# A change to a kernel

A Trainium2 kernel in raw Bass. Each change is traced through the code before it is run; then its result is given, and at the end why.

## The inputs

From the reference program:

~~~python
kernel_name = 'mk_xattn_ffn_d1_seqx_r8_2a81ad'
~~~

The reference program's inputs, by name, type and shape:

~~~text
x: float32 [128, 64, 128]
ctx_1024: float32 [128, 64, 128]
L0_xattn_Wq: float32 [128, 128]
L0_xattn_bq: float32 [128]
L0_xattn_Wk: float32 [128, 128]
L0_xattn_bk: float32 [128]
L0_xattn_Wv: float32 [128, 128]
L0_xattn_bv: float32 [128]
L0_ffn_W_router: float32 [8, 128]
L0_ffn_b_router: float32 [8]
L0_ffn_experts_inter: float32 [8, 128, 512]
L0_ffn_experts_out: float32 [8, 512, 128]
~~~

## The kernel

This version passes the check below. Parts that the changes do not touch are left out, as marked.

~~~python
import concourse.bass as bass
from concourse import mybir
from contextlib import ExitStack
F32 = mybir.dt.float32
F32R = mybir.dt.float32r
BF16 = mybir.dt.bfloat16
I32 = mybir.dt.int32
U32 = mybir.dt.uint32
ALU = mybir.AluOpType
ACT = mybir.ActivationFunctionType
AX = mybir.AxisListType
P = 128
BATCHES, SEQ, D = 128, 64, 128
HEADS, HD = 16, 8
EXPERTS, INNER, TOP_K = 8, 512, 2
TOKENS = BATCHES * SEQ
CAPACITY = -(-TOKENS * 5 // (EXPERTS * 4))
TILES = TOKENS // P
G = 4
CHUNKS = TILES // G
TOK = G * P
SLOTS = EXPERTS * CAPACITY
SLOT_TILES = CAPACITY // P
ROW_GATE, ROW_TOKEN, ROW = D, D + EXPERTS, D + EXPERTS + 8
PARTS = ROW // 16
NO_SLOT = 16384
LN_EPS, L2_EPS = 1e-5, 1e-12
RING = 6
ROWS_RING = 8
PLACES_RING = 4
IT = INNER // P
UNITS = [(0, 1), (1, 1)] + [(c, 2) for c in range(2, CHUNKS, 2)]
LAST = len(UNITS) - 1
DUO = 2 * G
UNASKED = SLOT_TILES * EXPERTS // TOP_K * 9 // 8
POOL_SUMS = (2, 3)
PAIR = 2
GROUPS = SLOT_TILES // PAIR
ALL_GROUPS = EXPERTS * GROUPS
PG = PAIR * P
STEPS = range(-1, CHUNKS + 3)
def valid(chunk):
    return 0 <= chunk < CHUNKS
def after(engine, sem, number):
    if number >= 0:
        engine.wait_ge(sem, number + 1)
def unit_of(chunk):
    return chunk if chunk < 2 else chunk // 2 + 1
def scatters(u):
    return UNITS[u][1] * G * TOP_K
def unasked(u):
    return min(max(UNASKED - UNITS[u][0] * G, 0) * TOP_K, scatters(u))
def may_be_full(u):
    return unasked(u) < scatters(u)
def first_half(s):
    return next((u for u, (first, number) in enumerate(UNITS) if first + number + 1 == s), None)
def second_half(s):
    return first_half(s - 1)
def tiles(u):
    first, number = UNITS[u]
    return slice(first % 2 * G, first % 2 * G + number * G)
class Local:
    def __init__(self, engine, sem):
        self.engine, self.sem, self.count, self.named = engine, sem, 0, {}
    def add(self, instruction, name=None):
        instruction.then_inc(self.sem, 1)
        self.count += 1
        self.named[name] = self.count
    def wait(self, name=None):
        self.engine.wait_ge(self.sem, self.named[name] if name else self.count)
def build(nc, x, ctx_t, wq_t, bq, wkv_t, bkv, wr_t, br, w_in, w_out, out, slots):
    with ExitStack() as stack:
        def sb(name, shape, dt=F32):
            return stack.enter_context(nc.sbuf_tensor(name, shape, dt))
        def sem(name):
            return stack.enter_context(nc.semaphore(name))
# ... lines 77 to 91 left out
        before = sb("before", [P, P], BF16)
# ... lines 93 to 142 left out
        wo_lo = sb("wo_lo", [P, 2, IT * D], F32R)
        xg = sb("xg", [P, 2, SLOT_TILES, ROW])
        gate = sb("gate", [P, 2, SLOT_TILES])
        filled = sb("filled", [P, EXPERTS, SLOT_TILES], U32)
        token = sb("token", [P, EXPERTS, SLOT_TILES], I32)
        xgt_hi = sb("xgt_hi", [P, 2, PG], F32R)
        xgt_lo = sb("xgt_lo", [P, 2, PG], F32R)
        hid_hi = sb("hid_hi", [P, 2, IT * PG], F32R)
        hid_lo = sb("hid_lo", [P, 2, IT * PG], F32R)
        yt = sb("yt", [P, 2, PG])
        y_sb = sb("y_sb", [P, 2, SLOT_TILES, D])
        ps0, ps1, ps2, ps3 = [stack.enter_context(nc.psum_tensor(f"ps{i}", [P, 1024], F32)) for i in range(4)]
        ps_kv = ps0[:, :].rearrange("p (g a d) -> p g a d", g=G, a=2)
        ps_state = ps1[:, :].rearrange("p (h g d) -> p h g d", h=2, g=G)
        ps_t, ps_q = ps2[:, 0:512], ps2[:, 512:1024]
        ps_o = ps3[:, 0:512].rearrange("p (g d) -> p g d", g=G)
        ps_logit = ps3[:, 512:512 + DUO * EXPERTS].rearrange("p (g e) -> p g e", g=DUO)
        ps_rank = ps3[:, 768:768 + DUO * EXPERTS].rearrange("p (g e) -> p g e", g=DUO)
        ps_last = ps3[:, 896:896 + EXPERTS]
        ps_count = ps3[:, 912:912 + EXPERTS]
        HALF = IT * PG // 2
        def output_at(i):
            return 0 if i == 1 else i - 2 if i > 2 else -1
        def turned(t):
            e, g = t // GROUPS, t % GROUPS
            u = e * (GROUPS + 1) + g + (g >= 2)
            return ps2[:, 512 * (u % 2):512 * (u % 2) + PG]
        def centred(e):
            return (ps0, ps1, ps2)[min(e, 2)][:, 0:INNER]
# ... lines 172 to 200 left out
        wi_centred, weights_high, weights_low = map(sem, ("wi_centred", "weights_high", "weights_low"))
        gates_made = sem("gates_made")
        rows_added = [sem(f"rows_added{b}") for b in range(2)]
        group_turned, xgt_high, xgt_low, up_done, hid_high, hid_low = map(
            sem, ("group_turned", "xgt_high", "xgt_low", "up_done", "hid_high", "hid_low"))
        yt_made, y_turned, down_done, y_made = map(sem, ("yt_made", "y_turned", "down_done", "y_made"))
        up_half, high_half, low_half = map(sem, ("up_half", "high_half", "low_half"))
        x_q = x.rearrange("(q p k g) d -> q p k g d", p=P, k=2, g=G)
        out_q = out[0:TOKENS, :].rearrange("(q p k g) r -> q p k g r", p=P, k=2, g=G)
        out_parts = out.rearrange("n (q w) -> (n q) w", q=PARTS)
        slots_e = slots.rearrange("(e p j) r -> e p j r", e=EXPERTS, p=P)
        def norms_of(s):
            return slice(0 if valid(s + 1) else 1, 2 if valid(s - 2) else 1)
        block = stack.enter_context(nc.Block())
        @block.sync
        def _(sp):
            def load(u):
                first, number = UNITS[u]
                last, b = first + number - 1, first % RING
                if last >= RING:
                    after(sp, x1_made, last - RING)
                    after(sp, kv_projected, last - RING)
                if u > 0:
                    sp.dma_start(x_sb[:, b:b + number], x_q[first // 2][:, first % 2:first % 2 + number]) \
                        .then_inc(x_loaded[u], 16)
                sp.dma_start(ct_sb[:, b:b + number, :], ctx_t[:, first * TOK:(first + number) * TOK]
                             .rearrange("d (k t) -> d k t", k=number)).then_inc(ct_loaded[u], 16)
            def store(u):
                if u is None:
                    return
                first, number = UNITS[u]
                b = first % ROWS_RING
                after(sp, place_ready, u)
                sp.dma_start(out_q[first // 2][:, first % 2:first % 2 + number], rows[:, b:b + number]) \
                    .then_inc(x1_stored[u], 16)
            def load_weights(e):
                par = e % 2
                sp.dma_start(wi_sb[:, par, :], w_in[e]).then_inc(weights_loaded[par], 16)
                sp.dma_start(wo_sb[:, par, :].rearrange("p (t h) -> p t h", t=IT),
                             w_out[e].rearrange("p (t h) -> p t h", t=IT)).then_inc(weights_loaded[par], 16)
            def load_slots(e):
                par = e % 2
                sp.dma_start(xg[:, par, 0:PAIR, :], slots_e[e][:, 0:PAIR, :]).then_inc(xg_begun[par], 16)
                sp.dma_start(xg[:, par, PAIR:SLOT_TILES, :], slots_e[e][:, PAIR:SLOT_TILES, :]) \
                    .then_inc(xg_loaded[par], 16)
            sp.dma_start(bkv_sb[:, :], bkv.rearrange("(a d) -> a d", a=1).broadcast_to([P, 2 * D])) \
# ... lines 247 to 266 left out
            for e in range(2, EXPERTS):
                sp.wait_ge(weights_low, 2 * (e - 2) + 2)
                load_weights(e)
                after(sp, group_turned, (e - 2) * GROUPS + GROUPS - 1)
                after(sp, gates_made, e - 2)
                sp.wait_ge(rows_added[e % 2], 16 * SLOT_TILES * (e // 2))
                load_slots(e)
        @block.gpsimd
        def _(pool):
# ... lines 276 to 290 left out
            def sum_squares(s):
                squares = sq[:, :, :, :].rearrange("p g a (h i) -> p (g a h) i", i=HD)
                sums_of = ss[:, :, :, :].rearrange("p g a h -> p (g a h)")
                after(pool, kv_squared, s)
                order.add(pool.tensor_tensor(fours[:, :, :], squares[:, :, 0:4], squares[:, :, 4:8], ALU.add))
                order.wait()
                order.add(pool.tensor_tensor(twos[:, :, :], fours[:, :, 0:2], fours[:, :, 2:4], ALU.add))
                order.wait()
                after(pool, kv_rooted, s - 1)
                order.add(pool.tensor_tensor(sums_of, twos[:, :, 0], twos[:, :, 1], ALU.add))
                order.wait()
                pool.tensor_scalar(sums_of, sums_of, L2_EPS * L2_EPS, None, ALU.max).then_inc(norms_ready, 1)
# ... lines 303 to 310 left out
            order.add(pool.affine_select(out=ident[:, :], in_=ident[:, :], compare_op=ALU.not_equal, fill=1.0,
                                         base=0, pattern=[[-1, P]], channel_multiplier=1))
            pool.affine_select(out=centre[:, :], in_=centre[:, :], compare_op=ALU.not_equal, fill=1.0 - 1.0 / D,
                               base=0, pattern=[[-1, P]], channel_multiplier=1)
            order.add(pool.affine_select(out=head_mask[:, :], in_=head_mask[:, :], compare_op=ALU.is_ge, fill=0.0,
                                         base=0, pattern=[[-HD, HEADS], [0, HD]], channel_multiplier=1))
            order.wait()
            pool.affine_select(out=head_mask[:, :], in_=head_mask[:, :], compare_op=ALU.is_ge, fill=0.0,
                               base=HD - 1, pattern=[[HD, HEADS], [0, HD]], channel_multiplier=-1)
            pool.affine_select(out=before[:, :], in_=before[:, :], compare_op=ALU.is_gt, fill=0.0,
                               base=0, pattern=[[1, P]], channel_multiplier=-1)
            pool.drain().then_inc(consts_made, 2)
            pool.iota(iota8[:, :], pattern=[[1, EXPERTS]], base=0, channel_multiplier=0,
                      allow_small_or_imprecise_dtypes=True)
            pool.iota(slot_no[:, :], pattern=[[1, SLOT_TILES]], base=0, channel_multiplier=SLOT_TILES,
                      allow_small_or_imprecise_dtypes=True)
            pool.iota(token_no[:, :], pattern=[[DUO * P * PARTS, TILES // DUO], [PARTS, DUO]], base=0,
                      channel_multiplier=DUO * PARTS)
            pool.iota(token[:, :, :], pattern=[[0, EXPERTS], [0, SLOT_TILES]], base=TOKENS * PARTS,
                      channel_multiplier=PARTS)
            pool.memset(zeros[:, :], 0.0)
            pool.memset(rows[:, :, :, ROW_TOKEN + 1:ROW], 0.0)
            pool.drain().then_inc(pads_cleared, 1)
            split_biases()
            for s in POOL_SUMS:
                sum_squares(s)
            def keep_pace(u, pair):
                c = sum(UNITS[u]) + 1
                if pair == 1 and valid(c):
                    after(pool, x1_made, c)
                if pair == 2 and valid(c + 2):
                    after(pool, q_projected, c + 2)
                if pair == 3 and valid(c + 3):
                    after(pool, kv_projected, c + 3)
                if pair == 4 and valid(c + 1):
                    after(pool, attended, c + 1)
                if pair == 5 and valid(c + 2):
                    after(pool, state_summed, c + 2)
                if pair == 6:
                    if valid(c + 3):
                        after(pool, q_projected, c + 3)
                    elif valid(c + 1):
                        after(pool, x1_made, c + 1)
                if pair == 7:
                    if valid(c + 4):
                        after(pool, kv_projected, c + 4)
                    elif valid(c + 2):
                        after(pool, x1_made, c + 2)
            def scatter(u, begin, end):
                first, number = UNITS[u]
                for j in range(begin, end):
                    c = first + j // (G * TOP_K)
                    if j % 2 == 0:
                        keep_pace(u, j // 2)
                    pool.indirect_dma_start(
                        slots[:, :], bass.IndirectOffsetOnAxis(ap=place_no[:, u % PLACES_RING, j:j + 1], axis=0),
                        rows[:, c % ROWS_RING, j // TOP_K % G, :], None, bounds_check=SLOTS - 1, oob_is_err=False,
                    ).then_inc(rows_sent[u], 16)
            for u in range(LAST + 1):
                if u < LAST:
                    after(pool, place_ready, u)
                    scatter(u, 0, unasked(u))
                if u < LAST and may_be_full(u):
                    least = pool.value_load(fewest[0:1, u:u + 1])
                    with pool.If(least < CAPACITY):
                        scatter(u, unasked(u), scatters(u))
                        pool.wait_ge(rows_sent[u], 16 * scatters(u))
                if u == LAST:
                    for w in range(LAST):
                        if unasked(w):
                            pool.wait_ge(rows_sent[w], 16 * unasked(w))
                    pool.wait_ge(last_counted, 1)
                    least = pool.value_load(fewest[0:1, u:u + 1])
                    with pool.If(least < CAPACITY):
                        after(pool, place_ready, u)
                        scatter(u, 0, scatters(u))
                        pool.wait_ge(rows_sent[u], 16 * scatters(u))
                        pool.sem_inc(slots_ready, 1)
                    with pool.Else():
                        pool.sem_inc(slots_ready, 1)
            for u in range(LAST + 1):
                pool.wait_ge(x1_stored[u], 16)
            pool.wait_ge(dummies_stored, 16)
            for e in range(EXPERTS):
                after(pool, gates_made, e)
                if e > 0:
                    pool.wait_ge(rows_added[(e - 1) % 2], 16 * SLOT_TILES * ((e - 1) // 2 + 1))
                for j in range(SLOT_TILES):
                    if j % PAIR == 0:
                        after(pool, y_made, e * GROUPS + j // PAIR)
                    pool.indirect_dma_start(
                        out_parts, bass.IndirectOffsetOnAxis(ap=token[:, e, j:j + 1], axis=0),
                        y_sb[:, e % 2, j, :], None, compute_op=ALU.add,
                    ).then_inc(rows_added[e % 2], 16)
            pool.drain()
            for b in range(2):
                pool.wait_ge(rows_added[b], 16 * SLOT_TILES * (EXPERTS // 2))
        @block.scalar
        def _(act):
            act.dma_start(x_sb[:, 0], x_q[0][:, 0]).then_inc(x_loaded[0], 16)
            act.dma_start(wq_sb[:, :], wq_t).then_inc(small_loaded, 16)
            act.dma_start(bq_sb[:, :], bq.rearrange("(p a) -> p a", a=1)).then_inc(small_loaded, 16)
            act.dma_start(wr_sb[:, :], wr_t).then_inc(small_loaded, 16)
            act.wait_ge(consts_made, 2)
            act.activation(unused[:, :], eps_sb[:, :], ACT.Sqrt)
            def roots(s):
                if valid(s + 1) or valid(s - 2):
                    after(act, var_ready, s + 1)
                    after(act, scales_ready, s)
                    act.activation(std[:, norms_of(s), :], mean_var[:, s % 2, norms_of(s), :, 1], ACT.Sqrt,
                                   bias=eps_sb[:, :]).then_inc(std_ready, 1)
            def norm1(n):
                after(act, scales_ready, n)
                after(act, x_turned, n - 2)
                for g in range(G):
                    ins = act.activation(xn[:, n % 2, g, :], x_sb[:, n % RING, g, :], ACT.Identity,
                                         scale=inv[:, (n - 1) % ROWS_RING, 0, g:g + 1], bias=shift[:, (n - 1) % 2, g:g + 1])
                ins.then_inc(x_normed, 1)
            def high_part(e, which):
                par = e % 2
                if which == 0:
                    after(act, wi_centred, e)
                    act.copy(wi_hi[:, par, :], centred(e)).then_inc(weights_high, 1)
                else:
                    act.wait_ge(weights_loaded[par], 32 * (e // 2 + 1))
                    act.copy(wo_hi[:, par, :], wo_sb[:, par, :]).then_inc(weights_high, 1)
            for s in STEPS:
                n, l = s + 1, s - 2
                u = second_half(s)
                if s == 0:
                    act.wait_ge(small_loaded, 16 * 4)
                if s == 0:
                    after(act, x_turned, s)
                    act.copy(xnt[:, :], ps_t).then_inc(xnt_made, 1)
                if valid(s):
                    after(act, kv_projected, s)
                    after(act, norms_ready, s - 1)
                    act.activation(sq[:, :, :, :], ps_kv, ACT.Square).then_inc(kv_squared, 1)
                if valid(s) and s > 0:
                    after(act, x_turned, s)
                    after(act, q_projected, s - 1)
                    act.copy(xnt[:, :], ps_t).then_inc(xnt_made, 1)
                if valid(s):
                    after(act, state_summed, s - 2)
                    act.copy(kvb[:, s % 2], ps_kv).then_inc(kv_copied, 1)
                    if u is None:
                        roots(s)
                if u is not None:
                    after(act, shift_ready, u)
                    act.activation(expo[:, tiles(u), :], shifted[:, tiles(u), :], ACT.Exp).then_inc(exp_ready, 1)
                    if s < CHUNKS + 2:
                        act.activation(unused[:, :], eps_sb[:, :], ACT.Sqrt)
                    if valid(s):
                        roots(s)
                if valid(l):
                    after(act, x1_turned, l)
                    after(act, logits_ready, l - 1)
                    act.copy(x1t[:, :], ps_t).then_inc(x1t_made, 1)
                if not valid(s):
                    roots(s)
                if valid(s):
                    after(act, norms_ready, s)
                    act.activation(kv_norm[:, :, :, :], ss[:, :, :, :], ACT.Sqrt).then_inc(kv_rooted, 1)
                    if s == 0:
                        norm1(n)
                    after(act, q_projected, s)
                    after(act, attended, s - 2)
                    act.activation(qt[:, s % 2, :], ps_q, ACT.Identity, bias=bq_sb[:, :]).then_inc(qt_made, 1)
                if valid(n) and s != 0:
                    norm1(n)
                if s in (CHUNKS, CHUNKS + 2):
                    for which in range(2):
                        high_part((s - CHUNKS) // 2, which)
            after(act, group_turned, 0)
            act.copy(xgt_hi[:, 0, :], turned(0)).then_inc(xgt_high, 1)
            act.wait_ge(up_half, 1)
            act.activation(hid_hi[:, 0, 0:HALF], ps0[:, 0:HALF], ACT.Relu).then_inc(high_half, 1)
            after(act, up_done, 0)
            act.activation(hid_hi[:, 0, HALF:], ps0[:, HALF:], ACT.Relu).then_inc(hid_high, 1)
            after(act, group_turned, 1)
            act.copy(xgt_hi[:, 1, :], turned(1)).then_inc(xgt_high, 1)
            for i in range(1, ALL_GROUPS + 2):
                t, y = i + 1, output_at(i)
                if 0 <= y:
                    after(act, down_done, y)
                    after(act, y_turned, y - 2)
                    act.copy(yt[:, y % 2, :], ps3[:, 512 * (y % 2):512 * (y % 2) + PG]).then_inc(yt_made, 1)
                if t < ALL_GROUPS:
                    after(act, group_turned, t)
                    after(act, up_done, t - 2)
                    act.copy(xgt_hi[:, t % 2, :], turned(t)).then_inc(xgt_high, 1)
                if 0 <= y:
                    e = y // GROUPS
                    if y % GROUPS == 0:
                        after(act, gates_made, e)
                        if e >= 2:
                            act.wait_ge(rows_added[e % 2], 16 * SLOT_TILES * (e // 2))
                    after(act, y_turned, y)
                    for q in range(PAIR):
                        j = y % GROUPS * PAIR + q
                        ins = act.activation(y_sb[:, e % 2, j, :],
                                             ps3[:, 512 * (y % 2) + PG + P * q:512 * (y % 2) + PG + P * (q + 1)],
                                             ACT.Copy, scale=gate[:, e % 2, j:j + 1])
                    ins.then_inc(y_made, 1)
                if i < ALL_GROUPS:
                    after(act, up_done, i)
                    after(act, down_done, i - 2)
                    act.activation(hid_hi[:, i % 2, :], [ps0, ps1][i % 2][:, :], ACT.Relu).then_inc(hid_high, 1)
                if i < ALL_GROUPS and i % GROUPS < 2 and 1 < i // GROUPS + 1 < EXPERTS:
                    high_part(i // GROUPS + 1, i % GROUPS)
        @block.vector
        def _(dve):
            order = Local(dve, dve_order)
            order.add(dve.memset(earlier[:, 0, :], 0.0))
            def spread(scalars, t):
                return scalars.broadcast_to([P, t.stop - t.start, EXPERTS])
            def stats(n):
                dve.wait_ge(x_loaded[unit_of(n)], 16)
                for g in range(G):
                    ins = dve.bn_stats(sums[:, (n - 1) % 2, 0, g, :], x_sb[:, n % RING, g, :])
                order.add(ins, "sums 1")
            def means(s):
                order.wait("sums 1" if valid(s + 1) else "sums 2")
                for ln in range(2)[norms_of(s)]:
                    for g in range(G):
                        ins = dve.bn_aggr(mean_var[:, s % 2, ln, g, :], sums[:, s % 2, ln, g, :])
                ins.then_inc(var_ready, 1)
            def invert(s):
                after(dve, std_ready, s + 1)
                order.add(dve.reciprocal(inv[:, s % ROWS_RING, norms_of(s), :], std[:, norms_of(s), :]), "inverse")
            def shift_means(s):
                order.wait("inverse")
                if valid(s + 1):
                    dve.scalar_tensor_tensor(shift[:, s % 2, :], mean_var[:, s % 2, 0, :, 0], -1.0,
                                             inv[:, s % ROWS_RING, 0, :], ALU.mult, ALU.mult).then_inc(scales_ready, 1)
                else:
                    dve.sem_inc(scales_ready, 1)
            def sum_squares(s):
                after(dve, kv_squared, s)
                order.add(dve.tensor_reduce(ss[:, :, :, :], sq[:, :, :, :].rearrange("p g a (h i) -> p g a h i", i=HD),
                                            AX.X, ALU.add), "squares")
            def guard_norms(s):
                order.wait("squares")
                dve.tensor_scalar(ss[:, :, :, :], ss[:, :, :, :], L2_EPS * L2_EPS, None, ALU.max).then_inc(norms_ready, 1)
            def mask_state(a):
                after(dve, state_summed, a)
                after(dve, attended, a - 1)
                dve.tensor_tensor(state[:, :, :, :].rearrange("p h g d -> p (h g) d"),
                                  ps_state.rearrange("p h g d -> p (h g) d"),
                                  head_mask[:, None, :].broadcast_to([P, 2 * G, D]),
                                  ALU.mult).then_inc(state_made, 1)
            def norm_products(s):
                after(dve, kv_rooted, s)
                order.add(dve.tensor_tensor(key_scale[:, :, :], kv_norm[:, :, 0, :], kv_norm[:, :, 1, :], ALU.mult), "norms")
            def invert_norms(s):
                order.wait("norms")
                order.add(dve.reciprocal(key_scale[:, :, :], key_scale[:, :, :]), "key scale")
            def scale_keys(s):
                after(dve, kv_copied, s)
                order.wait("key scale")
                keys = kvb[:, s % 2, :, 0, :].rearrange("p g (h i) -> p g h i", i=HD)
                dve.tensor_tensor(keys, keys, key_scale[:, :, :, None].broadcast_to([P, G, HEADS, HD]),
                                  ALU.mult).then_inc(kn_made, 1)
            def residual(a):
                after(dve, attended, a)
                if a >= ROWS_RING:
                    w = unit_of(a - ROWS_RING)
                    dve.wait_ge(x1_stored[w], 16)
                    dve.wait_ge(rows_sent[w], 16 * scatters(w))
                dve.tensor_tensor(rows[:, a % ROWS_RING, :, 0:D], x_sb[:, a % RING], ps_o, ALU.add).then_inc(x1_made, 1)
            def stats2(a):
                after(dve, x1_made, a)
                for g in range(G):
                    ins = dve.bn_stats(sums[:, a % 2, 1, g, :], rows[:, a % ROWS_RING, g, 0:D])
                order.add(ins, "sums 2")
            def inverse2(u):
                first, number = UNITS[u]
                k = (first + 2) % ROWS_RING
                return inv[:, k:k + number, 1, :]
            def by_chunk(tile):
                return tile.rearrange("p (k g) e -> p k g e", g=G)
            def scale_logits(u, part):
                first, number = UNITS[u]
                if u == LAST:
                    first, number = first + part - 1, 1
                t = slice(first % 2 * G, first % 2 * G + number * G)
                k = (first + 2) % ROWS_RING
                after(dve, logits_ready, first + number - 1)
                order.add(dve.tensor_tensor(by_chunk(scaled[:, t, :]), by_chunk(ps_logit[:, t, :]),
                                            inv[:, k:k + number, 1, :, None].broadcast_to([P, number, G, EXPERTS]),
                                            ALU.mult), "scaled")
            def experts_of(t, signal):
                order.wait("scaled")
# ... lines 604 to 615 left out
            def choices_of(t):
                number = t.stop - t.start
                order.wait("best numbers")
                order.add(dve.tensor_tensor(
                    chosen[:, t, :, :], best_no[:, t, 0:TOP_K, None].broadcast_to([P, number, TOP_K, EXPERTS]),
                    iota8[:, None, None, :].broadcast_to([P, number, TOP_K, EXPERTS]), ALU.is_equal), "chosen")
                order.add(dve.tensor_scalar(first_slot[:, t, :], best_no[:, t, 0:TOP_K], float(CAPACITY), float(NO_SLOT),
                                            ALU.mult, ALU.add), "first slots")
                order.wait("chosen")
                order.add(dve.tensor_tensor(either[:, t, :], chosen[:, t, 0, :], chosen[:, t, 1, :], ALU.add), "either")
            def step(s):
                n, a, l = s + 1, s - 1, s - 2
                p1, p2 = first_half(s), second_half(s)
                if p1 is not None:
                    early, late = (slice(0, G), slice(G, DUO)) if p1 == LAST else (None, tiles(p1))
                if p2 is not None:
                    first, number = UNITS[p2]
# ... lines 633 to 635 left out
                if p2 is not None:
                    after(dve, exp_ready, p2)
                    order.wait("either")
                    dve.scalar_tensor_tensor(routed[:, t, :], expo[:, t, :], 0.0, either[:, t, :], ALU.is_gt,
                                             ALU.mult).then_inc(routed_ready, 1)
                    order.add(dve.tensor_reduce(total[:, t], expo[:, t, :], AX.X, ALU.add), "total")
                if valid(n) or valid(l):
# ... lines 643 to 663 left out
                if p2 is not None:
                    after(dve, rank_ready, p2)
                    order.add(dve.scalar_tensor_tensor(fits[:, t, :], ps_rank[:, t, :], float(CAPACITY), routed[:, t, :],
                                                       ALU.is_lt, ALU.mult), "fits")
                    if may_be_full(p2) and p2 < LAST:
                        dve.tensor_reduce(fewest[0:1, p2:p2 + 1], ps_rank[0:1, t.start + unasked(p2) // TOP_K, :],
# ... lines 670 to 673 left out
                    dve.scalar_tensor_tensor(place[:, t, :], ps_rank[:, t, :], -float(NO_SLOT), fits[:, t, :], ALU.add,
                                             ALU.mult).then_inc(rank_taken, 1)
                if valid(n) or valid(l):
                    shift_means(s)
                if s == CHUNKS + 1:
                    choices_of(early)
                if p2 is not None:
                    order.wait("inverse total")
                    order.add(dve.tensor_tensor(coef[:, 0:number, :], total[:, t].rearrange("p (k g) -> p k g", g=G),
                                                inverse2(p2), ALU.mult), "coef")
                if valid(a):
                    mask_state(a)
                if p2 is not None:
                    after(dve, rank_taken, p2)
                    order.add(dve.tensor_tensor(
                        place_k[:, t, :, :], chosen[:, t, :, :],
                        place[:, t, None, :].broadcast_to([P, number * G, TOP_K, EXPERTS]), ALU.mult), "places by choice")
                if valid(s):
                    norm_products(s)
                if p2 is not None:
                    order.wait("coef")
                    dve.tensor_tensor(rows[:, k:k + number, :, ROW_GATE:ROW_TOKEN], by_chunk(expo[:, t, :]),
                                      coef[:, 0:number, :, None].broadcast_to([P, number, G, EXPERTS]), ALU.mult)
                    order.wait("places by choice")
                    order.add(dve.tensor_reduce(place_f[:, t, :], place_k[:, t, :, :], AX.X, ALU.add), "slots")
                if valid(s):
                    invert_norms(s)
                if p2 is not None:
                    dve.tensor_copy(rows[:, k:k + number, :, ROW_TOKEN].rearrange("p k g -> p (k g)").bitcast(I32),
                                    token_no[:, first * G:(first + number) * G])
                    order.wait("slots")
                    if p2 >= PLACES_RING:
                        dve.wait_ge(rows_sent[p2 - PLACES_RING], 16 * scatters(p2 - PLACES_RING))
                    dve.tensor_tensor(place_no[:, p2 % PLACES_RING, 0:columns],
                                      place_f[:, t, :].rearrange("p g k -> p (g k)"),
                                      first_slot[:, t, :].rearrange("p g k -> p (g k)"), ALU.add).then_inc(place_ready, 1)
                if valid(s):
                    scale_keys(s)
                if s == CHUNKS:
                    dve.wait_ge(last_summed, 1)
                    scale_logits(LAST, 1)
                    dve.tensor_reduce(fewest[0:1, LAST:LAST + 1], ps_last[0:1, :], AX.X, ALU.min).then_inc(last_counted, 1)
                if p1 is not None:
                    scale_logits(p1, 2)
                if valid(a):
                    residual(a)
                if p1 is not None:
                    experts_of(late, shift_ready)
                if valid(a):
                    stats2(a)
                if p1 is not None:
                    choices_of(late)
            def low_part(e, which):
                par = e % 2
                after(dve, weights_high, 2 * e + which)
                if which == 0:
                    dve.tensor_tensor(wi_lo[:, par, :], centred(e), wi_hi[:, par, :].bitcast(F32),
                                      ALU.subtract).then_inc(weights_low, 1)
                else:
                    dve.tensor_tensor(wo_lo[:, par, :], wo_sb[:, par, :], wo_hi[:, par, :].bitcast(F32),
                                      ALU.subtract).then_inc(weights_low, 1)
            for s in STEPS:
                if s == 0:
                    dve.wait_ge(small_loaded, 16 * 4)
                if s == 2:
                    dve.wait_ge(pads_cleared, 1)
                    dve.wait_ge(wr_turned, 1)
                    dve.tensor_copy(wr_mid[:, :], ps_logit[:, 0, :]).then_inc(wr_ready, 1)
                step(s)
            def turned_low(t):
                after(dve, xgt_high, t)
                dve.tensor_tensor(xgt_lo[:, t % 2, :], turned(t),
                                  xgt_hi[:, t % 2, :].bitcast(F32), ALU.subtract).then_inc(xgt_low, 1)
            def gates_of(e):
                par = e % 2
                dve.wait_ge(xg_loaded[par], 16 * (e // 2 + 1))
                if e >= 2:
                    after(dve, y_made, (e - 2) * GROUPS + GROUPS - 1)
                dve.tensor_copy(gate[:, par, :], xg[:, par, :, ROW_GATE + e])
                if e == 0:
                    order.wait("filled")
                dve.copy_predicated(token[:, e, :], filled[:, e, :],
                                    xg[:, par, :, ROW_TOKEN].bitcast(I32)).then_inc(gates_made, 1)
            turned_low(0)
            low_part(0, 1)
            dve.wait_ge(high_half, 1)
            dve.scalar_tensor_tensor(hid_lo[:, 0, 0:HALF], ps0[:, 0:HALF], 0.0, hid_hi[:, 0, 0:HALF].bitcast(F32),
                                     ALU.max, ALU.subtract).then_inc(low_half, 1)
            after(dve, hid_high, 0)
            dve.scalar_tensor_tensor(hid_lo[:, 0, HALF:], ps0[:, HALF:], 0.0, hid_hi[:, 0, HALF:].bitcast(F32),
                                     ALU.max, ALU.subtract).then_inc(hid_low, 1)
            dve.wait_ge(all_summed, 1)
            order.add(dve.tensor_tensor(filled[:, :, :], slot_no[:, None, :].broadcast_to([P, EXPERTS, SLOT_TILES]),
                                        ps_count[:, :, None].broadcast_to([P, EXPERTS, SLOT_TILES]), ALU.is_lt), "filled")
            turned_low(1)
            low_part(1, 0)
            gates_of(0)
            low_part(1, 1)
            for i in range(1, ALL_GROUPS):
                t = i + 1
                if t < ALL_GROUPS:
                    turned_low(t)
                    if t % GROUPS == 1:
                        gates_of(t // GROUPS)
                after(dve, hid_high, i)
                after(dve, down_done, i - 2)
                dve.scalar_tensor_tensor(hid_lo[:, i % 2, :], [ps0, ps1][i % 2][:, :], 0.0,
                                         hid_hi[:, i % 2, :].bitcast(F32), ALU.max,
                                         ALU.subtract).then_inc(hid_low, 1)
                if i % GROUPS < 2 and 1 < i // GROUPS + 1 < EXPERTS:
                    low_part(i // GROUPS + 1, i % GROUPS)
        @block.tensor
        def _(pe):
            def idle_products(number):
                for _ in range(number):
                    pe.matmul(ps_q[:, 0:P], ones[:, :], ones[:, :], start=True, stop=True)
            pe.wait_ge(ones_made, 1)
            idle_products(52)
            pe.wait_ge(consts_made, 2)
            def centre_wi(e):
                pe.wait_ge(weights_loaded[e % 2], 32 * (e // 2 + 1))
                pe.matmul(centred(e), centre[:, :], wi_sb[:, e % 2, :], start=True, stop=True).then_inc(wi_centred, 1)
            def turn_input(n):
                after(pe, x_normed, n)
                for g in range(G):
                    ins = pe.transpose(ps_t[:, P * g:P * (g + 1)], xn[:, n % 2, g, :], ident[:, :])
                ins.then_inc(x_turned, 1)
            for s in STEPS:
                n, a, l = s + 1, s - 1, s - 2
                u = second_half(s)
                if valid(a):
                    after(pe, kn_made, a)
                    after(pe, state_made, a - 1)
                    for g in range(G):
                        for h in range(2):
                            half = slice(SEQ * h, SEQ * (h + 1))
                            ins = pe.matmul(ps_state[:, h, g, :], kvb[half, a % 2, g, 0, :], kvb[half, a % 2, g, 1, :],
                                            start=True, stop=True)
                    ins.then_inc(state_summed, 1)
                if valid(l):
                    after(pe, x1_made, l)
                    after(pe, xnt_made, min(s, CHUNKS - 1))
                    after(pe, x1t_made, l - 1)
                    for g in range(G):
                        ins = pe.transpose(ps_t[:, P * g:P * (g + 1)], rows[:, l % ROWS_RING, g, 0:D], ident[:, :])
                    ins.then_inc(x1_turned, 1)
                if s == CHUNKS:
                    after(pe, qt_made, CHUNKS - 1)
                    idle_products(35)
                if s == CHUNKS + 1:
                    idle_products(8)
                if s == 0:
                    pe.wait_ge(small_loaded, 16 * 4)
                    pe.matmul(ps_logit[:, 0, :], centre[:, :], wr_sb[:, :], start=True, stop=True).then_inc(wr_turned, 1)
                if valid(s):
                    after(pe, xnt_made, s)
                    after(pe, qt_made, s - 1)
                    pe.matmul(ps_q, wq_sb[:, :], xnt[:, :], start=True, stop=True).then_inc(q_projected, 1)
                if valid(n):
                    if s == -1:
                        pe.wait_ge(kv_consts_loaded, 16)
                    pe.wait_ge(ct_loaded[unit_of(n)], 16)
                    after(pe, kv_copied, s)
                    if n == 0:
                        for g in range(G):
                            pe.matmul(ps0[:, 256 * g:256 * (g + 1)], ct_sb[:, 0, P * g:P * (g + 1)], wkv_sb[:, :],
                                      start=g % 2 == 0, stop=False)
                        turn_input(0)
                        pe.wait_ge(bias_ready, 1)
                        for g in range(G):
                            ins = pe.matmul(ps0[:, 256 * g:256 * (g + 1)], ones[:, :], bkv_rows[:, :],
                                            start=False, stop=g % 2 == 1)
                    else:
                        for g in range(G):
                            bank = ps0[:, 256 * g:256 * (g + 1)]
                            pe.matmul(bank, ct_sb[:, n % RING, P * g:P * (g + 1)], wkv_sb[:, :], start=True, stop=False)
                            ins = pe.matmul(bank, ones[:, :], bkv_rows[:, :], start=False, stop=True)
                    ins.then_inc(kv_projected, 1)
                if u is not None:
                    after(pe, routed_ready, u)
                    t = tiles(u)
                    pe.matmul(ps_rank[:, t, :], before[:, :], routed[:, t, :], start=True, stop=False)
                    for g in range(1, t.stop - t.start):
                        pe.matmul(ps_rank[:, t.start + g:t.stop, :], ones[:, :], routed[:, t.start:t.stop - g, :],
                                  start=False, stop=False)
                    pe.matmul(ps_rank[:, t, :], ones[:, :],
                              earlier[:, u % 2, None, :].broadcast_to([P, t.stop - t.start, EXPERTS]),
                              start=False, stop=True).then_inc(rank_ready, 1)
                if s == CHUNKS:
                    after(pe, kv_copied, CHUNKS - 1)
# ... lines 864 to 895 left out
                if valid(n) and n > 0:
                    if valid(l):
                        after(pe, x1t_made, l)
                    else:
                        after(pe, xnt_made, s)
                    turn_input(n)
            idle_products(5)
            def turn_back(y):
                after(pe, yt_made, y)
                after(pe, y_made, y - 2)
                for q in range(PAIR):
                    ins = pe.transpose(ps3[:, 512 * (y % 2) + PG + P * q:512 * (y % 2) + PG + P * (q + 1)],
                                       yt[:, y % 2, P * q:P * (q + 1)], ident[:, :])
                ins.then_inc(y_turned, 1)
            def turn(t):
                e, g = t // GROUPS, t % GROUPS
                if g < 2:
                    pe.wait_ge((xg_begun, xg_loaded)[g][e % 2], 16 * (e // 2 + 1))
                if g == 3 and e + 1 < EXPERTS:
                    after(pe, weights_low, 2 * (e + 1))
                else:
                    after(pe, xgt_low, t - 1 if g == 2 else t - 2)
                for q in range(PAIR):
                    ins = pe.transpose(turned(t)[:, P * q:P * (q + 1)],
                                       xg[:, e % 2, g * PAIR + q, 0:D], ident[:, :])
                ins.then_inc(group_turned, 1)
            def up(i, k):
                par = i // GROUPS % 2
                bank = [ps0, ps1][i % 2][:, PG * k:PG * (k + 1)]
                w_hi, w_lo = (w[:, par, P * k:P * (k + 1)] for w in (wi_hi, wi_lo))
                pe.matmul(bank, w_hi, xgt_hi[:, i % 2, :], start=True, stop=False)
                pe.matmul(bank, w_hi, xgt_lo[:, i % 2, :], start=False, stop=False)
                return pe.matmul(bank, w_lo, xgt_hi[:, i % 2, :], start=False, stop=True)
            def down(m, k):
                par = m // GROUPS % 2
                bank = ps3[:, 512 * (m % 2):512 * (m % 2) + PG]
                h_hi, h_lo = (h[:, m % 2, PG * k:PG * (k + 1)] for h in (hid_hi, hid_lo))
                w_hi, w_lo = (w[:, par, D * k:D * (k + 1)] for w in (wo_hi, wo_lo))
                pe.matmul(bank, w_hi, h_hi, start=(k == 0), stop=False)
                pe.matmul(bank, w_hi, h_lo, start=False, stop=False)
                return pe.matmul(bank, w_lo, h_hi, start=False, stop=(k == IT - 1))
# ... lines 937 to 956 left out
            ins.then_inc(down_done, 1)
            for i in range(1, ALL_GROUPS + 2):
                t, m, y = i + 1, i - 1, output_at(i)
                if t < ALL_GROUPS:
                    turn(t)
                if i < ALL_GROUPS:
                    e = i // GROUPS
                    if i % GROUPS == 0:
                        after(pe, weights_low, 2 * e)
                    if i == 1:
# ... lines 967 to 973 left out
                    ins.then_inc(up_done, 1)
                    if i % GROUPS == 0 and 1 < e + 1 < EXPERTS:
                        centre_wi(e + 1)
                elif 0 <= y:
                    turn_back(y)
                if 0 < m < ALL_GROUPS:
                    if m % GROUPS == 0:
                        after(pe, weights_low, 2 * (m // GROUPS) + 1)
                    after(pe, hid_low, m)
                    after(pe, y_made, m - 2)
                    for k in range(IT):
                        ins = down(m, k)
                    ins.then_inc(down_done, 1)
def kernel(x, ctx_1024, L0_xattn_Wq, L0_xattn_bq, L0_xattn_Wk, L0_xattn_bk, L0_xattn_Wv, L0_xattn_bv,
# ... lines 988 to 992 left out
    arrays = {
# ... lines 994 to 996 left out
        "bq": np.asarray(L0_xattn_bq),
        "wkv_t": np.concatenate([np.asarray(L0_xattn_Wk).T, np.asarray(L0_xattn_Wv).T], axis=1),
        "bkv": np.concatenate([np.asarray(L0_xattn_bk), np.asarray(L0_xattn_bv)]),
        "wr_t": np.asarray(L0_ffn_W_router).T,
# ... lines 1001 to 1005 left out
    drams = [nc.dram_tensor(name + "_dram", a.shape, F32, kind="ExternalInput").ap() for name, a in arrays.items()]
    out = nc.dram_tensor("out_dram", (TOKENS + P, ROW), F32, kind="ExternalOutput").ap()
    slots = nc.dram_tensor("slots_dram", (SLOTS, ROW), F32).ap()
# ... lines 1009 to 1013 left out
~~~

## The check

Each version is built for the chip and then run in the instruction-level simulator with its race detector on. The run must end, and the outputs must be finite and agree with the reference within bounds. A version can fail by a data race, a semaphore race, a deadlock, NaN or inf, wrong values, a read of memory that it has not written, or a refusal by the build. The simulator fills memory that was never written with NaN and refuses most reads of bytes that still belong to an earlier tile.

## Change 1, to the kernel above

~~~diff
--- before.py
+++ after.py
@@ -398,10 +398,16 @@
                 for j in range(SLOT_TILES):
                     if j % PAIR == 0:
                         after(pool, y_made, e * GROUPS + j // PAIR)
-                    pool.indirect_dma_start(
-                        out_parts, bass.IndirectOffsetOnAxis(ap=token[:, e, j:j + 1], axis=0),
-                        y_sb[:, e % 2, j, :], None, compute_op=ALU.add,
-                    ).then_inc(rows_added[e % 2], 16)
+                    if e == 0:
+                        pool.indirect_dma_start(
+                            out_parts, bass.IndirectOffsetOnAxis(ap=token[:, e, j:j + 1], axis=0),
+                            y_sb[:, e % 2, j, :], None,
+                        ).then_inc(rows_added[e % 2], 16)
+                    else:
+                        pool.indirect_dma_start(
+                            out_parts, bass.IndirectOffsetOnAxis(ap=token[:, e, j:j + 1], axis=0),
+                            y_sb[:, e % 2, j, :], None, compute_op=ALU.add,
+                        ).then_inc(rows_added[e % 2], 16)
             pool.drain()
             for b in range(2):
                 pool.wait_ge(rows_added[b], 16 * SLOT_TILES * (EXPERTS // 2))
@@ -499,7 +505,7 @@
                     after(act, group_turned, t)
                     after(act, up_done, t - 2)
                     act.copy(xgt_hi[:, t % 2, :], turned(t)).then_inc(xgt_high, 1)
-                if 0 <= y:
+                if GROUPS <= y:
                     e = y // GROUPS
                     if y % GROUPS == 0:
                         after(act, gates_made, e)
@@ -769,8 +775,21 @@
             low_part(1, 0)
             gates_of(0)
             low_part(1, 1)
-            for i in range(1, ALL_GROUPS):
-                t = i + 1
+            def first_outputs(y):
+                after(dve, gates_made, 0)
+                after(dve, y_turned, y)
+                for q in range(PAIR):
+                    j = y * PAIR + q
+                    ins = dve.scalar_tensor_tensor(y_sb[:, 0, j, :],
+                                                   ps3[:, 512 * (y % 2) + PG + P * q:512 * (y % 2) + PG + P * (q + 1)],
+                                                   gate[:, 0, j:j + 1], xg[:, 0, j, 0:D], ALU.mult, ALU.add)
+                ins.then_inc(y_made, 1)
+            for i in range(1, ALL_GROUPS + 2):
+                t, y = i + 1, output_at(i)
+                if 0 <= y < GROUPS:
+                    first_outputs(y)
+                if i >= ALL_GROUPS:
+                    continue
                 if t < ALL_GROUPS:
                     turned_low(t)
                     if t % GROUPS == 1:
~~~

### Trace

1. The diff, hunk by hunk.
 - gpsimd: for `e == 0` the ten indirect DMAs from `y_sb[:, 0, j, :]` into `out_parts` lose `compute_op=ALU.add`. The semaphore stays `rows_added[0]`, +16 each.
 - scalar: `if 0 <= y` becomes `if GROUPS <= y`. ACT no longer writes `y_sb` for groups 0..4, and drops those waits on `gates_made` and `y_turned` and those increments of `y_made`.
 - vector: new `first_outputs(y)` reads `ps3`, `gate[:, 0]` and `xg[:, 0, j, 0:D]`, writes `y_sb[:, 0]` and increments `y_made`. The loop now runs to `ALL_GROUPS + 2`, with a `continue` from `ALL_GROUPS` on.

2. Constants. CAPACITY = ceil(8192*5/32) = 1280, SLOT_TILES = 10, GROUPS = 5, ALL_GROUPS = 40, PG = 256, ROW = 144, PARTS = 9. `output_at` gives i=1→0, 2→-1, 3→1, 4→2, 5→3, 6→4, 7→5, 41→39. DVE therefore calls `first_outputs` at i = 1, 3, 4, 5, 6. At i = 40 and 41, y is 38 and 39, so nothing runs before `continue`. Total `y_made` is 5 from DVE plus 35 from ACT, 40 as before.

3. Values. Before, `out` held x1 from `store` and expert 0 added gate*y. Now the row written is `ps3 * gate + xg[..., 0:D]`. A slot row is a copy of `rows[..., :]`, whose first D columns come from `residual`, the same x1 that `store` sends to `out`. A filled slot thus writes x1 + gate*y over x1, while a token not held by expert 0 keeps its stored x1. Both forms touch 128 floats starting at index*16. The sum agrees up to rounding.

4. Can the plain write land before the x1 store, or lose an addition? Pool first waits `x1_stored[u]` for every u, then `dummies_stored`. Expert 1 waits `rows_added[0] >= 160`, which is all ten full increments, before its first accumulating DMA. The Trainium skill says the full 16 means the data has landed, so no add of another expert overlaps expert 0's writes.

5. Do the ten plain writes overlap each other? Real tokens occur once per expert. Unfilled slots point at the dummy row `TOKENS + p`, the same row for every j, so two unfilled slots of one partition would write one dummy row with no wait between. That needs expert 0 to hold fewer than 1280 tokens. There are 16384 choices over 8 experts, a mean of 2048, and `UNASKED` = 45 tiles out of 64 is built on experts filling early. Overlap is unlikely on a near-balanced draw, though the inputs are not printed. The base already had the same overlap as accumulates. This remains a small risk, and confined to dummy rows.

6. Operands of the new instruction. in0 is PSUM [P,128], the scalar is SBUF `gate[:, 0, j:j+1]`, in1 is SBUF `xg`, and the output is SBUF fp32. There is one PSUM tensor input, which VectorE is allowed. All start at partition 0, so no quadrants differ.

7. Who wrote `gate` and `xg`? `gates_of(0)` runs before the loop; `after(dve, gates_made, 0)` supplies the semaphore for the same-engine read of `gate`. `xg` tiles 2..9 are covered by the wait on `xg_loaded[0]` in `gates_of(0)`. Tiles 0..1 signal `xg_begun`: PE's `turn(0)` waits for it, then `group_turned`, ACT's `xgt_high`, and DVE's `turned_low(0)` wait on that chain. Both halves are in before the read.

8. Overwrite of `xg[:, 0]`: `load_slots(2)` previously raced only PE and gate readers; is the new, later reader covered? SP waits `rows_added[0] >= 160`. The last DMA pair (j = 8, 9) waits `y_made >= 5`, which needs `first_outputs(4)`. The reload follows the last new read. `y_sb[:, 0]` is next written by ACT for e = 2, after the same `rows_added[0] >= 160`.

9. PSUM banks. DVE reads bank y%2 of `ps3`, columns 256..511, after `y_turned` y. ACT's read of the lower half comes before `yt_made`, hence before `turn_back(y)`. The next writer of that bank is `down(y+2)`, which waits `after(pe, y_made, m - 2)`; `turn_back(y+2)` waits `y_made, y - 2`. ACT's `yt` copy of y+2 waits `down_done` y+2. No other engine is in the bank during the read.

10. Waits ACT lost. The `yt[:, y % 2]` rewrite still has `after(act, y_turned, y - 2)`; `xgt_hi` still has `up_done, t - 2`, which implies the low part was made; `hid_hi` still has `down_done, i - 2`. None leaned on the removed wait.

11. Deadlock? DVE at trip i now stops at `y_turned` y before `turned_low(i+1)`. What does PE need to reach `turn_back(y)`?
 - Trip 1: `turn(2)` needs `xgt_low` 1, made before the loop; `yt_made` 0 needs `down_done` 0, signalled before PE's loop.
 - Trip 3: `turn(4)` has g = 4 and needs `xgt_low` 2, from DVE trip 1. `turn_back(1)` needs `yt_made` 1, which needs `down(1)` from PE trip 2, which needs `hid_low` 1 from DVE trip 1.
 - Trip 6: `turn(7)` has g = 2 and needs `xgt_low` 6, from DVE trip 5. `turn_back(4)` needs `down(4)` of PE trip 5 (`hid_low` 4, `y_made` index 2) and `y_made` index 2, all from DVE trips up to 4.
 The printed `down(m)` at the end of PE trip i needs only `hid_low` i-1. SP blocked in `load_slots(2)` holds back `load_weights(3)`, not needed until `centre_wi(3)` at PE trip 10. Nothing in PE's printed trip i asks for DVE's trip i before the turn back.

12. `y_made` now has two incrementing engines. Can ACT's y = 5 increment come before DVE's y = 4, so that `>= 5` is met by either? ACT's y = 5 waits `y_turned` 5, from PE trip 7. `up(7)` reads `xgt_lo[:, 1]` of group 7, which DVE makes in `turned_low(7)`, after `first_outputs(4)` in trip 6. If `turn_back(5)` follows the wait for that operand on PE, the handover is ordered. The printed waits alone (`gates_made` 1, `down_done` 5, `y_made` index 3) reach only DVE trip 5. The placement of `turn_back` is in lines 967 to 973, left out, so this order is not confirmed by print.

13. Consequence for data of that handover: `down(6)` also waits `hid_low` 6, made after `first_outputs(4)`, so bank 0 is safe regardless. The counting of the semaphore, and with it what waits for `y_made` >= 5, depends on the unseen placement.

14. Weighing. Values, buffers, banks and waits close on printed lines. The riskiest new access is DVE's read of `xg[:, 0]` against `load_slots(2)`, closed by `sp.wait_ge(rows_added[e % 2], 16 * SLOT_TILES * (e // 2))`. Left open are the handover of `y_made` (a possible semaphore race) and overlapping dummy rows (a possible data race), neither shown by print. The forecast is a pass.

Verdict before the run: it passes the check (chance of passing: 77 in 100).

### Result

The version passed the check. It also gave the right result on a Trainium2 chip.

## Why change 1 passed

A near version failed with a data race:

~~~text
RaceCondition: Single-core race (core 0)
READ(gate) without proper synchronization with prior op WRITE(gate) which is DVE instruction #718, but this READ is only synchronized with DVE instructions through #717.
Prior Instruction I-3087 : DVE TensorCopy wait:S[xg_loaded0]>=16 out=[dt.float32@gate_set:[[20, 128], [1, 10]]] in=[dt.float32@xg_set+128:[[2880, 128], [144, 10]]] 
[cut]
~~~

From that version to this one:

~~~diff
--- before.py
+++ after.py
@@ -777,4 +777,5 @@
             low_part(1, 1)
             def first_outputs(y):
+                after(dve, gates_made, 0)
                 after(dve, y_turned, y)
                 for q in range(PAIR):
~~~

The new DVE reader of `gate` could most easily have broken. `gates_of(0)` writes it with `dve.tensor_copy(gate[:, par, :], ...)`; `first_outputs` then reads `gate[:, 0, j:j + 1]` on the same engine. Queue position is not the order the check asks for.

The line that keeps it right is `after(dve, gates_made, 0)`. `gates_made` is incremented by the `copy_predicated` issued behind that `tensor_copy`, and the passing run shows the check accepts this as covering the copy. In the kernel before the change ACT read `gate` under `after(act, gates_made, e)`.

The near version lacks only this line. Its message names DVE TensorCopy I-3087, writing `gate_set`, as instruction #718, and says the READ(gate) is synchronized only through #717. The remaining `after(dve, y_turned, y)` leads back through the turn, `yt` and the down product, and no printed wait on that path names `gates_made` (for group 0 the down product is in left-out lines). The reader's instruction is cut from the message; `first_outputs(0)` is likely.

The rule comes from the message, and the Trainium skill agrees: DRAIN does not make a same-engine read-after-write safe. It also says one intervening DVE op removed the stale read; `copy_predicated` and `low_part(1, 1)` stand between here, so harm on a chip is unclear (near version on a chip: not run).

The trace in hindsight. Step 7 decided it: it named `after(dve, gates_made, 0)` as the semaphore for the same-engine read of `gate`.

Step 11 is false in "needs only `hid_low` i-1". `down(m)` also waits `after(pe, y_made, m - 2)`, index i-3, and `weights_low` when m is a multiple of 5. At PE trip 6 that index is 3, made in DVE trip 5, so no cycle follows.

Step 12 rested on left-out lines for the place of `turn_back(5)`; the pass settles that the check finds no semaphore race on `y_made`. Step 10's "implies the low part was made" also leans on `up` waits that are partly left out. Step 5 guessed at the fill of expert 0; the pass shows no race reported on dummy rows for this input.

To carry over. When a read moves to the engine that wrote the bytes, check that the moved read still waits, directly or through a chain of other engines' waits, on a semaphore incremented by that write or by a later compute instruction of that engine, or has an explicit drain between, as the Trainium skill says the per-op DRAIN does not make a same-engine VectorE read-after-write safe.
